# A change to a kernel

A Trainium2 kernel in raw Bass. Each change is traced through the code before it is run; then its result is given, and at the end why.

## The inputs

From the reference program:

~~~python
kernel_name = 'mk_seq_preln_d1_jaxref_r8_38cda3'
_drawn_inputs = setup_inputs
def setup_inputs(seed: int=0):
    np.random.seed(seed)
    _w = jnp.asarray
    def _L0_attn_setup():
        import jax, jax.numpy as jnp
        import numpy as np
        HEADS, D_MODEL, D_V = (16, 128, 64)
        D_K = D_MODEL // HEADS
        key = jax.random.key(seed)
        k1, k2, k3, k4, k5 = jax.random.split(key, 5)
        B, T = (2, 256)
        s = 1.0 / np.sqrt(D_MODEL)
        return {'x': jax.random.normal(k1, (B, T, D_MODEL), dtype=jnp.float32), 'Wq': jax.random.normal(k2, (D_MODEL, HEADS * D_K), dtype=jnp.float32) * s, 'Wk': jax.random.normal(k3, (D_MODEL, HEADS * D_K), dtype=jnp.float32) * s, 'Wv': jax.random.normal(k4, (D_MODEL, HEADS * D_V), dtype=jnp.float32) * s, 'Wo': jax.random.normal(k5, (HEADS * D_V, D_MODEL), dtype=jnp.float32) * (1.0 / np.sqrt(HEADS * D_V))}
    _L0_attn_in = _L0_attn_setup()
    def _L0_ffn_setup():
        import jax, jax.numpy as jnp
        import numpy as np
        NUM_EXPERTS = 8
        EXPERT_CAPACITY = 2.0
        key = jax.random.key(seed)
        k1, k2, k3, k4 = jax.random.split(key, 4)
        B, T, C, H, E = (4, 512, 128, 512, NUM_EXPERTS)
        x = jax.random.normal(k1, (B, T, C), jnp.float32)
        gate_w = jax.random.normal(k2, (C, E), jnp.float32) * 0.02
        w1 = jax.random.normal(k3, (E, C, H), jnp.float32) * 0.02
        w2 = jax.random.normal(k4, (E, H, C), jnp.float32) * 0.02
        return {'x': x, 'gate_w': gate_w, 'w1': w1, 'w2': w2}
    _L0_ffn_in = _L0_ffn_setup()
    _d = {'L0_attn_x': _L0_attn_in['x'], 'L0_attn_Wq': _L0_attn_in['Wq'], 'L0_attn_Wk': _L0_attn_in['Wk'], 'L0_attn_Wv': _L0_attn_in['Wv'], 'L0_attn_Wo': _L0_attn_in['Wo'], 'L0_ffn_gate_w': _L0_ffn_in['gate_w'], 'L0_ffn_w1': _L0_ffn_in['w1'], 'L0_ffn_w2': _L0_ffn_in['w2']}
    _x0 = _d['L0_attn_x']
    _d['L0_attn_x'] = jax.random.normal(jax.random.fold_in(jax.random.key(seed), 1), (16, 256, 128), dtype=_x0.dtype)
    del _x0
    return _d
def setup_inputs(seed=0):
    import zlib
    import numpy as np
    out = dict(_drawn_inputs(seed))
    spreads = {}
    factors = {'L0_ffn_gate_w': 5.358, 'L0_ffn_w1': 4.79, 'L0_ffn_w2': 4.711}
    for name, (base, spread) in spreads.items():
        noise = np.random.default_rng([zlib.crc32(name.encode()), seed]).standard_normal(out[name].shape)
        drawn = base * np.exp(spread * noise) if base else spread * noise
        out[name] = jnp.asarray(drawn.astype(out[name].dtype))
    for name, factor in factors.items():
        out[name] = (out[name] * factor).astype(out[name].dtype)
    return out
~~~

## The kernel

This version passes the check below. Parts that the changes do not touch are left out, as marked.

~~~python
import numpy as np
import concourse.bass as bass
from concourse import mybir
from contextlib import ExitStack
F32 = mybir.dt.float32
F32R = mybir.dt.float32r
BF16 = mybir.dt.bfloat16
U32 = mybir.dt.uint32
ALU = mybir.AluOpType
ACT = mybir.ActivationFunctionType
AX = mybir.AxisListType
P = 128
B, T, D = 16, 256, 128
TB = T // P
H, DK, DV = 16, 8, 64
HG = 4
G = H // HG
ROWS = P // HG
HALF = P // 2
UNITS = B * G
E, FF = 8, 512
CAP = 2 * T // E
HC = FF // P
EPS = 1e-5
MASKED = -1e30
RING = 2
# ... lines 27 to 30 left out
LAST = B - QB
# ... lines 32 to 42 left out
def has(index, n):
    return not isinstance(index, int) or 0 <= index < n
def await_count(engine, sem, count):
    if not isinstance(count, int) or count > 0:
        engine.wait_ge(sem, count)
def bcast(ap, axis, n):
    ap = ap.unsqueeze(axis)
    shape = list(ap.shape)
    shape[axis] = n
    return ap.broadcast_to(shape)
def f32(ap):
    return ap.bitcast(F32)
def block_kernel(nc, x, w_q, w_k, w_v, w_o, gate_w, w1, w2, out):
    x_tiles = x.rearrange("b (t p) d -> p (b t) d", p=P)
    out_tiles = out.rearrange("b (t p) d -> p (b t) d", p=P)
    with ExitStack() as ctx:
# ... lines 59 to 62 left out
        def sem(name):
            return ctx.enter_context(nc.semaphore(name))
        x_all = sb("x_all", [P, B * TB, D])
# ... lines 66 to 70 left out
        neg_half = sb("neg_half", [P, TB])
        eps_sb = sb("eps_sb", [P, TB])
        holds_wait = sb("holds_wait", [P, 1])
        holds_gelu = sb("holds_gelu", [P, 1])
        bn6 = sb("bn6", [P, TB, 6])
        mv1 = sb("mv1", [P, TB, 2])
        var1 = sb("var1", [P, TB])
        rstd1 = sb("rstd1", [P, TB])
        bn6b = sb("bn6b", [P, TB, 6])
        mv2 = sb("mv2", [P, TB, 2])
        var2 = sb("var2", [P, TB])
        rstd2 = sb("rstd2", [P, TB])
        neg_max = sb("neg_max", [P, RING, 2, HG])
        sums = sb("sums", [P, RING, 2, HG])
# ... lines 85 to 90 left out
        is_low = sb("is_low", [P, 2])
        hi_sign = sb("hi_sign", [P, 2])
# ... lines 93 to 106 left out
        with ExitStack() as early:
# ... lines 108 to 110 left out
            k_diag = [k_diag_even, sa("k_diag_odd", [P, G, HG, T], F32R)]
            qT = [sa(f"qT{r}", [P, G, T], F32R) for r in range(RING)]
# ... lines 113 to 117 left out
            wv_hi = sa("wv_hi", [P, H * DV], F32R)
            wv_lo = sa("wv_lo", [P, H * DV], F32R)
            qk_hi = sa("qk_hi", [P, 2, T], F32R)
            qk_lo = sa("qk_lo", [P, 2, T], F32R)
# ... lines 122 to 124 left out
            ident_bf = sa("ident_bf", [P, P], BF16)
            causal = sa("causal", [P, P], BF16)
# ... lines 127 to 131 left out
            wv_raw = sa("wv_raw", [P, H * DV])
            xT_hi = [sa(f"xT_hi{r}", [P, T], F32R) for r in range(RING)]
            xT_lo = [sa(f"xT_lo{r}", [P, T], F32R) for r in range(RING)]
            wqk_raw = sa("wqk_raw", [P, 2, H * DK])
            wqk_hi = sa("wqk_hi", [P, 2, H * DK], F32R)
            wqk_lo = sa("wqk_lo", [P, 2, H * DK], F32R)
            xn1 = sa("xn1", [P, TB, D])
# ... lines 139 to 150 left out
        q_rows = nc.dram_tensor("q_rows", [H, 4, DK, T], F32).ap()
        k_rows = nc.dram_tensor("k_rows", [H, 4, DK, T], F32).ap()
        tok_rows = nc.dram_tensor("tok_rows", [P, CAP], BF16).ap()
        s0_ps = ps("s0_ps", [P, HG, P])
        s1_ps = ps("s1_ps", [P, HG, T])
        t_ps = [ps(f"t_ps{r}", [P, 512]) for r in range(RING)]
        ctx_ps = ps("ctx_ps", [P, 2, T])
        misc_ps = [ps(f"misc_ps{r}", [P, 512]) for r in range(RING)]
        pick_ps = [misc_ps[0][:, :].rearrange("p (e s) -> p e s", e=E),
                   s0_ps[:, :, :].rearrange("p i (a s) -> p (i a) s", a=2)]
        h_ps = [s1_ps[:, 2 * r:2 * r + 2, :] for r in range(RING)]
        y_ps = t_ps[1][:, :].rearrange("p (q d) -> p q d", q=QB)
        side_ps = t_ps[0]
        out_ps = ctx_ps[:, :, :].rearrange("p t (a d) -> p t a d", a=2)
        last_out_ps = [to.rearrange("p (t a d) -> p t a d", t=TB, a=2)
                       for to in (misc_ps[0][:, :], s0_ps[:, :, :].rearrange("p i q -> p (i q)"),
                                  t_ps[0][:, :], misc_ps[1][:, :])]
        last_place = [half for part in (xin_hi[0], xin_lo[0]) for half in
                      (part[:, 0:EP, :, :].rearrange("p e q s -> p e (q s)"),
# ... lines 170 to 176 stand in the diff
            return out_ps if b < LAST else last_out_ps[b - LAST]
        def place_of(b):
# ... lines 179 to 185 stand in the diff
        consts2 = sem("consts2")
        zeroed = [sem(f"zeroed{r}") for r in range(RING)]
        halves = sem("halves")
        w_hi = sem("w_hi")
        w_lo = sem("w_lo")
        bn1_done = sem("bn1_done")
        stats1 = sem("stats1")
        var1_done = sem("var1_done")
        rstd1_done = sem("rstd1_done")
        xn1_ready = sem("xn1_ready")
        xT_done = sem("xT_done")
        xT_hi_done = sem("xT_hi_done")
        xT_ready = sem("xT_ready")
        qk_done = sem("qk_done")
# ... lines 200 to 210 stand in the diff
        v_ready = sem("v_ready")
        s0_done = sem("s0_done")
        s1_done = sem("s1_done")
        max0 = sem("max0")
        max1 = sem("max1")
        exp0 = sem("exp0")
        exp1 = sem("exp1")
        filled0 = sem("filled0")
# ... lines 219 to 271 left out
        QK_LOADS = 16 * (1 + HG)
        Q_HI, Q_LO = (0, q_rows, (0, 1)), (0, q_rows, (2, 3))
        K_HI, K_LO = (1, k_rows, (0, 2)), (1, k_rows, (1, 3))
        def store_rows(engine, source, rows):
            w, to, copies = rows
            for copy in copies:
                engine.dma_start(to[:, copy, :, :], f32(source[:, w, :])).then_inc(qk_stored, 16)
# ... lines 279 to 290 left out
        def _(sp):
            def load_x(i):
                part = slice(XPARTS[i] * TB, XPARTS[i + 1] * TB)
                sp.dma_start(x_all[:, part, :], x_tiles[:, part, :]).then_inc(x_loaded[i], 16)
            def load_rows(b, groups, loaded, heads=range(HG)):
                sp.dma_start(f32(qT[b % RING][:, groups, :]),
                             q_rows.rearrange("(j i) r d t -> (i r d) j t", j=G)[:, groups, :]).then_inc(loaded, 16)
                for i in heads:
                    sp.dma_start(f32(k_diag[b % RING][i * ROWS:(i + 1) * ROWS, groups, i, :]),
# ... lines 300 to 307 stand in the diff
                sp.wait_ge(qk_hi_done, b + 1)
                await_count(sp, qk_loaded, QK_LOADS * b)
                store_rows(sp, qk_hi, Q_HI)
                if b > 0:
# ... lines 312 to 322 stand in the diff
                else:
                    load_rows(b, slice(0, G), qk_loaded)
                if b == 1:
                    for i in range(2, len(XPARTS) - 1):
                        load_x(i)
                if b == 4:
                    sp.dma_start(w1_raw[:, :, :], w1.rearrange("e c h -> c e h")).then_inc(w1_loaded, 16)
                if b == 6:
                    sp.dma_start(w2_first[:, :, :, :], w2_parts[:, 0:EP, :, :]).then_inc(w2_loaded, 16)
            rows = tok_rows.rearrange("(b e) s -> b (e s)", e=E)
            def store_toks(p):
                part = slice(p * HALF, (p + 1) * HALF)
                sp.wait_ge(row_ready[p], 1)
                sp.dma_start(tok_rows[part, :], tok_row[:, :]).then_inc(row_stored, 16)
                sp.wait_ge(row_stored, 16 * (p + 1))
            def load_toks(i):
                await_count(sp, pick_ready, (i - 1) * LB)
# ... lines 340 to 346 stand in the diff
            load_toks(0)
            load_toks(1)
            sp.wait_ge(ctx_done, UNITS - G)
            sp.dma_start(w2_rest[:, :, :, :], w2_parts[:, EP:E, :, :]).then_inc(w2_loaded, 16)
# ... lines 351 to 355 left out
            with sp.Fori(0, B) as b:
                sp.wait_ge(out_ready, b + 1)
                sp.dma_start(out_tiles[:, bass.ds(b * TB, TB), :], x_all[:, bass.ds(b * TB, TB), :]).then_inc(stored, 16)
            sp.wait_ge(stored, 16 * B)
        @block.gpsimd
        def _(pool):
            nc.gpsimd.memset(ident[:, :], 0.0).then_inc(consts, 1)
            nc.gpsimd.memset(ident_bf[:, :], 0.0).then_inc(consts, 1)
            nc.gpsimd.memset(causal[:, :], 0.0).then_inc(consts, 1)
            nc.gpsimd.memset(neg_half[:, :], -0.5)
            nc.gpsimd.memset(eps_sb[:, :], EPS).then_inc(consts, 1)
# ... lines 367 to 372 left out
            def mask_shapes():
# ... lines 374 to 380 left out
                for a, base in ((0, -HALF), (1, HALF)):
                    nc.gpsimd.affine_select(out=low_rows_of[:, a, :], in_=low_rows_of[:, a, :], compare_op=ALU.not_equal,
                                            fill=1.0, base=base, pattern=[[-1, P]], channel_multiplier=1).then_inc(halves, 1)
                pool.wait_ge(halves, 3)
            def half_products():
                lower, upper = slice(0, HALF), slice(HALF, P)
                for rows, a in ((lower, 0), (upper, 1)):
                    nc.gpsimd.tensor_copy(half_masks[rows, 0, :], causal_halves[rows, a, :])
                    nc.gpsimd.tensor_copy(half_masks[rows, 1, :], causal_halves[rows, a, :])
                nc.gpsimd.tensor_copy(half_rows[lower, 0, :], ident_bf[lower, :])
                nc.gpsimd.tensor_copy(half_rows[upper, 0, :], low_rows_of[upper, 0, :])
                nc.gpsimd.tensor_copy(half_rows[lower, 1, :], low_rows_of[lower, 1, :])
                nc.gpsimd.tensor_copy(half_rows[upper, 1, :], ident_bf[upper, :]).then_inc(halves, 1)
                pool.wait_ge(halves, 4)
                for at in (HALF - 1, P - 1):
                    nc.gpsimd.affine_select(out=half_masks[:, 1, :], in_=half_masks[:, 1, :], compare_op=ALU.not_equal,
                                            fill=MASKED, base=-at, pattern=[[0, HALF]], channel_multiplier=1).then_inc(halves, 1)
                    nc.gpsimd.affine_select(out=half_rows[:, 1, lower], in_=half_rows[:, 1, lower], compare_op=ALU.not_equal,
                                            fill=1.0, base=-at, pattern=[[0, HALF]], channel_multiplier=1).then_inc(halves, 1)
                    nc.gpsimd.affine_select(out=half_rows[:, 1, upper], in_=half_rows[:, 1, upper], compare_op=ALU.not_equal,
                                            fill=0.0, base=-at, pattern=[[0, HALF]], channel_multiplier=1).then_inc(halves, 1)
                    pool.wait_ge(halves, 7 if at < HALF else 10)
            def norm1_scale(b):
                pool.wait_ge(stats1, b + 1)
# ... lines 405 to 410 stand in the diff
                pool.wait_ge(var2_done, b + 1)
                nc.gpsimd.tensor_tensor(rstd2[:, :], var2[:, :], neg_half[:, :], ALU.pow).then_inc(rstd2_done, 1)
            def split_w1(e):
                pool.wait_ge(w1_hi_done, e // 2 + 1)
                nc.gpsimd.tensor_tensor(w1_lo[:, e, :], w1_raw[:, e, :], f32(w1_hi[:, e, :]),
                                        ALU.subtract).then_inc(w1_ready, 1)
            def batch(b, par):
                for j in range(G):
                    u, r = b * G + j, j % RING
                    if j == 1 and has(b + 2, B):
                        norm1_scale(b + 2)
                    if j == 0 and has(b - 2, B):
                        norm_scale(b - 2)
                    if has(u, UNITS):
                        pool.wait_ge(inv0, u + 1)
                        await_count(pool, t_done, (u - 1) * 3)
                        nc.gpsimd.tensor_tensor(
                            probn[r][:, 0:HG * P].rearrange("p (i k) -> p i k", i=HG),
                            prob[r][:, 0:HG * P].rearrange("p (i k) -> p i k", i=HG),
                            bcast(inv[:, r, 0, :], 2, P), ALU.mult).then_inc(normed, 1)
                    if has(u, UNITS):
                        pool.wait_ge(inv1, u + 1)
                        nc.gpsimd.tensor_tensor(
                            probn[r][:, HG * P:].rearrange("p (i k) -> p i k", i=HG),
                            prob[r][:, HG * P:].rearrange("p (i k) -> p i k", i=HG),
                            bcast(inv[:, r, 1, :], 2, T), ALU.mult).then_inc(normed, 1)
# ... lines 437 to 446 stand in the diff
            nc.gpsimd.iota(tok_no[:, :], pattern=[[P, TB]], base=0, channel_multiplier=1,
                           allow_small_or_imprecise_dtypes=True).then_inc(numbered, 1)
            nc.gpsimd.iota(col_no[:, :], pattern=[[1, T]], base=0, channel_multiplier=0,
                           allow_small_or_imprecise_dtypes=True).then_inc(numbered, 1)
# ... lines 451 to 457 left out
            for m in range(B):
                parts = y_parts[m // QB % RING]
                pool.wait_ge(y_hi_ready, m + 1)
                nc.gpsimd.tensor_tensor(parts[:, :, m % EP, 1, :], y_sb[m % RING][:, :, :],
# ... lines 462 to 477 stand in the diff
                    nc.scalar.activation(own_w_hi[:, w, :].rearrange("p (i r d) -> p i r d", i=HG, r=4),
                                         bcast(f32(wqk_hi[:, w, 0:HG * DK]).rearrange("p (i d) -> p i d", i=HG), 2, 4),
                                         ACT.Copy).then_inc(own_w, 1)
            def split_norms(b, par, source=misc_ps[0]):
                act.wait_ge(xT_done, b + 1)
                nc.scalar.activation(xT_hi[par][:, :], source[:, 0:T], ACT.Copy).then_inc(xT_hi_done, 1)
            def split_qk(b):
                act.wait_ge(qk_done, b + 1)
# ... lines 486 to 491 stand in the diff
                nc.scalar.activation(v_sb[vb][:, q % 2, (q // 2) * 512:(q // 2 + 1) * 512],
                                     source[:, :], ACT.Copy).then_inc(v_ready, 1)
            def exps(r, block_, scores, keys, first, done):
                for i in range(HG):
                    last = nc.scalar.activation(
                        prob[r][:, first + i * keys:first + (i + 1) * keys], scores[:, i, :], ACT.Exp,
                        bias=neg_max[:, r, block_, i:i + 1], accum_out=sums[:, r, block_, i:i + 1])
                last.then_inc(done, 1)
            def copy_turned(w, rm):
                act.wait_ge(t_done, w * 3 + 1)
                await_count(act, ctx_done, w - 1)
                nc.scalar.activation(probT[rm][:, 0:512], t_ps[rm][:, :], ACT.Copy).then_inc(t_act, 1)
            def copy_turned_late(w, rm):
                act.wait_ge(t_done, w * 3 + 2)
                nc.scalar.activation(probT[rm][:, 512:1024], t_ps[1 - rm][:, :], ACT.Copy).then_inc(t_act, 1)
            def copy_xg(b):
                act.wait_ge(xn2_ready, b + 1)
                nc.scalar.activation(xg_hi[:, bass.ds(b * TB, TB), :], xn2[:, :, :], ACT.Copy).then_inc(xg_hi_done, 1)
            def split_w1(ep):
                pair = slice(2 * ep, 2 * ep + 2)
# ... lines 512 to 516 left out
            def weights(p):
# ... lines 518 to 539 left out
            def batch(b, par):
                for j in range(G):
                    u = b * G + j
                    r1, r2, rm = (j + 1) % RING, j % RING, (j + 1) % RING
                    if has(u + 1, UNITS):
                        act.wait_ge(max0, u + 2)
                        await_count(act, normed, u * 2)
                        exps(r1, 0, s0_ps, P, 0, exp0)
                    if j == 2 and has(b + 2, B):
                        split_norms(b + 2, par)
# ... lines 550 to 555 left out
                    if has(u + 1, UNITS):
                        act.wait_ge(max1, u + 2)
                        exps(r1, 1, s1_ps, T, HG * P, exp1)
# ... lines 559 to 562 left out
                    if has(u + 2, UNITS):
                        copy_values(u + 2, (j + 2) % G, par if j < 2 else 1 - par)
                    if j == 1 and has(b - 2, B):
                        copy_xg(b - 2)
                    if at(u, (41,)):
# ... lines 568 to 597 stand in the diff
            copy_turned_late(63, 1)
            copy_xin(3)
            nc.scalar.activation(holds_gelu[:, :], eps_sb[:, 0:1], ACT.Gelu)
            copy_xg(B - 2)
            for ep in range(len(W1_UNITS), EP):
                split_w1(ep)
            for n in range(B + 2):
# ... lines 605 to 607 left out
                if n < B:
# ... lines 609 to 613 left out
                    await_count(act, y_done, n - 1)
# ... lines 615 to 633 left out
        def _(dve):
            def norm_stats(src, bn, mv, bn_done, bn_count, stats_done):
                nc.vector.memset(holds_wait[:, :], 0.0)
                for tb in range(TB):
                    last = nc.vector.bn_stats(bn[:, tb, :], src(tb))
                last.then_inc(bn_done, 1)
                dve.wait_ge(bn_done, bn_count)
                nc.vector.memset(holds_wait[:, :], 0.0)
                for tb in range(TB):
                    last = nc.vector.bn_aggr(mv[:, tb, :], bn[:, tb, :])
                last.then_inc(stats_done, 1)
            def norm(dst, src, mv, rstd, done):
                for tb in range(TB):
                    last = nc.vector.tensor_scalar(dst[:, tb, :], src(tb), mv[:, tb, 0:1], rstd[:, tb:tb + 1],
                                                   ALU.subtract, ALU.mult)
                last.then_inc(done, 1)
            def split_qk_weights():
                dve.wait_ge(w_hi, 2)
                nc.vector.scalar_tensor_tensor(out=wqk_lo[:, 0, :], in0=wqk_raw[:, 0, :], scalar=DK ** -0.5,
                                               in1=f32(wqk_hi[:, 0, :]), op0=ALU.mult, op1=ALU.subtract).then_inc(w_lo, 1)
                nc.vector.tensor_tensor(wqk_lo[:, 1, :], wqk_raw[:, 1, :], f32(wqk_hi[:, 1, :]),
                                        ALU.subtract).then_inc(w_lo, 1)
            def sign_copies():
                dve.wait_ge(consts2, 1)
                for w, low in enumerate((ident[:, :].rearrange("p (a l c) -> p a l c", a=HG, l=2)[:, :, 1, :],
                                         ident[:, :].rearrange("p (a l c) -> p a l c", a=2 * HG, l=2)[:, :, 1, :])):
                    nc.vector.tensor_reduce(out=is_low[:, w:w + 1], in_=low, axis=AX.XY, op=ALU.add).then_inc(signs, 1)
                dve.wait_ge(signs, 2)
                nc.vector.tensor_scalar(hi_sign[:, :], is_low[:, :], -2.0, 1.0, ALU.mult, ALU.add).then_inc(signs, 1)
            def repeat_weights():
                dve.wait_ge(w_lo, 2)
                for w in range(2):
                    nc.vector.tensor_copy(own_w_lo[:, w, :].rearrange("p (i r d) -> p i r d", i=HG, r=4),
                                          bcast(wqk_lo[:, w, 0:HG * DK].rearrange("p (i d) -> p i d", i=HG), 2, 4)
                                          ).then_inc(own_w, 1)
# ... lines 669 to 691 stand in the diff
                norm(xn1, lambda tb: x_all[:, b * TB + tb, :], mv1, rstd1, xn1_ready)
            def split_norms(b, par, source=misc_ps[0]):
                dve.wait_ge(xT_hi_done, b + 1)
                nc.vector.tensor_tensor(xT_lo[par][:, :], source[:, 0:T], f32(xT_hi[par][:, :]),
                                        ALU.subtract).then_inc(xT_ready, 1)
            def split_qk(b):
                dve.wait_ge(qk_hi_done, b + 1)
                nc.vector.tensor_tensor(qk_lo[:, :, :], misc_ps[0][:, :].rearrange("p (a t) -> p a t", a=2),
                                        f32(qk_hi[:, :, :]), ALU.subtract).then_inc(qk_lo_done, 1)
            def add_x(b):
                tiles = bass.ds(b * TB, TB)
                dve.wait_ge(wo_done, (b + 1) * G)
                nc.vector.tensor_tensor(x_all[:, tiles, :], misc_ps[1][:, 0:T].rearrange("p (t d) -> p t d", t=TB),
                                        x_all[:, tiles, :], ALU.add).then_inc(x1_ready, 1)
            def norm2_stats(b):
                dve.wait_ge(x1_ready, b + 1)
                await_count(dve, rstd2_done, b)
                norm_stats(lambda tb: x_all[:, b * TB + tb, :], bn6b, mv2, bn2_done, b + 1, stats2)
            def norm2(b):
                dve.wait_ge(rstd2_done, b + 1)
                await_count(dve, x2T_done, b)
# ... lines 713 to 722 left out
            def split_xg(b):
                dve.wait_ge(xg_hi_done, b + 1)
                tiles = bass.ds(b * TB, TB)
# ... lines 726 to 781 left out
            def slots(p):
                dve.wait_ge(twiceT_done[p], 1)
                for to, at_ in ((slot_tok, T), (slot_prob, T + HALF)):
                    by_pair = side_ps[:, at_:at_ + HALF].rearrange("p (b ep h) -> p h ep b", b=PASS, h=2)
                    for half in range(2):
                        rows = slice(half * CAP, (half + 1) * CAP)
# ... lines 788 to 823 left out
            def add_out(b):
                tiles = slice(b * TB, (b + 1) * TB)
# ... lines 826 to 839 left out
            def batch(b, par):
                for j in range(G):
# ... lines 842 to 885 left out
                    if has(u + 2, UNITS):
                        dve.wait_ge(s0_done, u + 3)
                        nc.vector.tensor_reduce(out=neg_max[:, r2, 0, :], in_=s0_ps[:, :, :], axis=AX.X,
# ... lines 889 to 902 left out
                    if at(u, (63,)):
                        split_xin(0)
                        picks(3)
                        split_xin(1)
# ... lines 907 to 939 stand in the diff
            batches(dve, batch)
            copy_context(62, 0)
            split_xin(2)
            copy_turned(63, 1)
# ... lines 944 to 957 left out
            for n in range(B + 2):
# ... lines 959 to 1001 left out
                if has(b, LAST):
                    await_count(dve, out_done, b - 1)
# ... lines 1004 to 1007 left out
        def _(pe):
            pe.wait_ge(consts2, 3)
            def split_product(out_, w_h, w_l, x_h, x_l):
                nc.tensor.matmul(out_, w_h, x_h, start=True, stop=False)
                nc.tensor.matmul(out_, w_h, x_l, start=False, stop=False)
# ... lines 1013 to 1022 stand in the diff
                    last = nc.tensor.transpose(to[:, tb * P:(tb + 1) * P], xn1[:, tb, :], ident[:, :])
                last.then_inc(xT_done, 1)
            def queries_keys(xb):
                for w in range(2):
                    last = split_product(misc_ps[0][:, w * T:(w + 1) * T], wqk_hi[:, w, :], wqk_lo[:, w, :],
                                         xT_hi[xb][:, :], xT_lo[xb][:, :])
                last.then_inc(qk_done, 1)
            def values(q, xb, to=misc_ps[0]):
                toks = slice((q % 2) * P, (q % 2 + 1) * P)
                cols = slice((q // 2) * 512, (q // 2 + 1) * 512)
                split_product(to[:, :], xT_hi[xb][:, toks], xT_lo[xb][:, toks],
                              wv_hi[:, cols], wv_lo[:, cols]).then_inc(v_done, 1)
# ... lines 1035 to 1051 stand in the diff
                q0 = probn[rm][:, 0:HG * P].rearrange("p (i k) -> p i k", i=HG)
                q1 = probn[rm][:, HG * P:].rearrange("p (i k) -> p i k", i=HG)
                for f in range(2):
                    await_count(pe, *((t_act, w * 2) if f == 0 else (t_dve, w)))
                    t = t_ps[rm if f == 0 else 1 - rm][:, :].rearrange("p (i q) -> p i q", i=2)
                    for i in range(2):
# ... lines 1058 to 1060 left out
            def turn_last(w, rm):
                pe.wait_ge(t_act, w * 2 + 1)
                q1 = probn[rm][:, HG * P:].rearrange("p (i k) -> p i k", i=HG)
                t = t_ps[rm][:, :].rearrange("p (i q) -> p i q", i=HG)
# ... lines 1065 to 1067 left out
            def contexts(w, g, vb, r):
                pe.wait_ge(t_act, w * 2 + 2)
                pe.wait_ge(t_dve, w + 1)
                pe.wait_ge(v_ready, w - g + 2 * (g // 2) + 2)
                await_count(pe, ctx_ready, w)
# ... lines 1073 to 1156 left out
            def out_product(b, pairs):
                for tb in range(TB):
                    for ep in pairs:
                        last = nc.tensor.matmul(out_ps_of(b)[:, tb, :, :], place_of(b)[:, ep, tb * P:(tb + 1) * P],
                                                y_parts[b // QB % RING][:, b % QB, ep, :, :],
                                                start=(ep == 0 and (b < LAST or tb == 0)), stop=(ep == EP - 1),
                                                skip_group_check=b >= LAST)
                return last
            def batch(b, par):
                for j in range(G):
# ... lines 1167 to 1190 left out
                    if j == 1 and has(b - 2, B):
                        pe.wait_ge(xn2_ready, b - 1)
                        pe.wait_ge(v_ready, u + 2 if has(u + 1, UNITS) else UNITS)
                        await_count(pe, gate_ready, b - 2 if has(b - 3, B) else 0)
                        turn_norms(b - 2, misc_ps[0])
                    if has(u - 3, UNITS):
                        w, g = u - 3, (j - 3) % G
                        pe.wait_ge(ctx_ready, w + 1)
                        if g == 0:
                            await_count(pe, x1_ready, b)
                        if isinstance(u, int) and w == 0:
                            pe.wait_ge(wo_loaded, 32)
                        project(w, g, rm)
                    if has(u - 1, UNITS):
                        turn_last(u - 1, rm)
                    if at(u, (62,)):
                        gather(0)
# ... lines 1208 to 1213 stand in the diff
                        if at(u, (0,)):
                            pe.wait_ge(qk_lo_done, 2)
                        if at(u, (44,)):
                            pe.wait_ge(rounds[0], 1)
                        if j == 0:
                            await_count(pe, gate_ready, b - 2 if has(b - 3, B) else 0)
                        if j == 1:
                            await_count(pe, x2T_ready, b - 1 if has(b - 2, B) else 0)
                        if j == 2 and has(b + 2, B):
                            pe.wait_ge(xT_ready, b + 3)
# ... lines 1224 to 1257 stand in the diff
            contexts(62, 2, 1, 0)
            pe.wait_ge(ctx_ready, 62)
            project(61, 1, 1)
            turn_last(63, 1)
# ... lines 1262 to 1346 left out
~~~

## The check

Each version is built for the chip and then run in the instruction-level simulator with its race detector on. The run must end, and the outputs must be finite and agree with the reference within bounds. A version can fail by a data race, a semaphore race, a deadlock, NaN or inf, wrong values, a read of memory that it has not written, or a refusal by the build. The simulator fills memory that was never written with NaN and refuses most reads of bytes that still belong to an earlier tile. The race detector takes semaphore waits and drains, with what follows from them, as order. Queue order serves between TensorE's matmuls and transposes, except in the row-tile case below; on another engine it does not order a compute instruction's write after an earlier compute instruction's read, whatever the distance. It also counts as data races, when nothing orders them, two engines on one PSUM bank and 32-partition quadrant, reads included; two matmuls from different row tiles of one tiling mode into one bank and quadrant; and two Pool instructions in which different Q7 cores both read or both write the same 16 partitions, the cores being counted from each operand's start partition. A wait on an engine's compute instruction covers its earlier compute instructions. Most reads of SBUF or PSUM bytes last written under another tensor's name are refused, padding included.

## Change 1, to the kernel above

~~~diff
--- before.py
+++ after.py
@@ -170,7 +170,7 @@
                        part[:, EP:E, :, :].rearrange("p e q s -> p e (q s)"))]
         own_w_hi, own_w_lo = [k_diag[1][:, 0, k, :].rearrange("p (w c) -> p w c", w=2) for k in range(2)]
         own_hi = k_diag[1][:, 0, 2:4, :]
-        own_ps = misc_ps[1][:, :].rearrange("p (w t) -> p w t", w=2)
+        own_ps = [misc_ps[1][:, 0:T], t_ps[0][:, 0:T]]
         def w2_of(e):
             return w2_first[:, e, :, :] if e < EP else w2_rest[:, e - EP, :, :]
         def out_ps_of(b):
@@ -179,7 +179,7 @@
             return place[b % RING][:, :, :] if b < LAST else last_place[b - LAST]
         XPARTS = (0, 1, 4, 8, 12, 16)
         x_loaded = [sem(f"x_loaded{i}") for i in range(len(XPARTS) - 1)]
-        wqk_loaded = sem("wqk_loaded")
+        wqk_loaded = [sem(f"wqk_loaded{w}") for w in range(2)]
         wv_loaded = sem("wv_loaded")
         wo_loaded = sem("wo_loaded")
         consts = sem("consts")
@@ -200,11 +200,12 @@
         qk_hi_done = sem("qk_hi_done")
         qk_lo_done = sem("qk_lo_done")
         qk_stored = sem("qk_stored")
-        zeroed_own = sem("zeroed_own")
         signs = sem("signs")
         own_w = sem("own_w")
+        wv_lo_done = sem("wv_lo_done")
         own_done = sem("own_done")
-        own_hi_done = sem("own_hi_done")
+        own_q_hi_done = sem("own_q_hi_done")
+        own_k_hi_done = sem("own_k_hi_done")
         own_ready = sem("own_ready")
         qk_loaded = sem("qk_loaded")
         v_done = sem("v_done")
@@ -300,8 +301,9 @@
                                  k_rows.rearrange("(j i) r d t -> i (r d) j t", j=G)[i][:, groups, :]).then_inc(loaded, 16)
             w2_parts = w2.rearrange("e (k p) c -> p e k c", p=P)
             load_x(0)
+            sp.dma_start(wqk_raw[:, 1, :], w_k).then_inc(wqk_loaded[1], 16)
+            load_x(1)
             sp.dma_start(wv_raw[:, :], w_v).then_inc(wv_loaded, 16)
-            load_x(1)
             sp.dma_start(wo_sb[:, :, :], w_o.rearrange("(c p) n -> p c n", p=P)).then_inc(wo_loaded, 16)
             sp.dma_start(gate_sb[:, :], gate_w).then_inc(wo_loaded, 16)
             for b in range(B):
@@ -312,11 +314,10 @@
                     store_rows(sp, qk_hi, K_HI)
                 sp.wait_ge(qk_lo_done, b + 1)
                 store_rows(sp, qk_lo, Q_LO)
-                if b > 0:
-                    store_rows(sp, qk_lo, K_LO)
+                store_rows(sp, qk_lo, K_LO)
                 sp.wait_ge(qk_stored, QK_STORES * (b + 1))
                 if b < RING:
-                    sp.wait_ge(zeroed[b], 3 + b)
+                    sp.wait_ge(zeroed[b], G)
                 await_count(sp, s1_done, G * (b - 1))
                 if b == 0:
                     load_rows(b, slice(1, G), qk_loaded, range(2))
@@ -340,7 +341,7 @@
                 if i < RING:
                     sp.wait_ge(qk_done, B)
                     sp.wait_ge(xT_done, B)
-                    sp.wait_ge(w_lo, 3)
+                    sp.wait_ge(wv_lo_done, 1)
                 sp.dma_start(toks[i % RING][:, :, :],
                              bcast(rows[i * LB:(i + 1) * LB, :], 0, P)).then_inc(toks_loaded[i], 16)
             store_toks(0)
@@ -405,6 +406,14 @@
                 nc.gpsimd.tensor_tensor(var1[:, :], mv1[:, :, 1], eps_sb[:, :], ALU.add).then_inc(var1_done, 1)
                 pool.wait_ge(var1_done, b + 1)
                 nc.gpsimd.tensor_tensor(rstd1[:, :], var1[:, :], neg_half[:, :], ALU.pow).then_inc(rstd1_done, 1)
+            def first_scale():
+                pool.wait_ge(var1_done, 1)
+                nc.gpsimd.tensor_tensor(rstd1[:, :], var1[:, :], neg_half[:, :], ALU.pow).then_inc(rstd1_done, 1)
+            def second_scale():
+                pool.wait_ge(stats1, 2)
+                nc.gpsimd.tensor_tensor(var2[:, :], mv2[:, :, 1], eps_sb[:, :], ALU.add).then_inc(var1_done, 1)
+                pool.wait_ge(var1_done, 2)
+                nc.gpsimd.tensor_tensor(rstd2[:, :], var2[:, :], neg_half[:, :], ALU.pow).then_inc(rstd1_done, 1)
             def norm_scale(b):
                 pool.wait_ge(stats2, b + 1)
                 nc.gpsimd.tensor_tensor(var2[:, :], mv2[:, :, 1], eps_sb[:, :], ALU.add).then_inc(var2_done, 1)
@@ -437,10 +446,13 @@
                     if at(u, SPLIT_UNITS):
                         split_w1(u - SPLIT_UNITS[0])
             mask_shapes()
-            norm1_scale(0)
+            first_scale()
             pool.wait_ge(rstd1_done, 1)
+            second_scale()
+            pool.wait_ge(rstd1_done, 2)
             half_products()
-            norm1_scale(1)
+            pool.wait_ge(w_hi, 3)
+            nc.gpsimd.tensor_tensor(wv_lo[:, :], wv_raw[:, :], f32(wv_hi[:, :]), ALU.subtract).then_inc(wv_lo_done, 1)
             for j in range(1, G):
                 nc.gpsimd.tensor_scalar(k_diag[1][:, j, :, :].rearrange("p i t -> p (i t)"),
                                         eps_sb[:, 0:1].broadcast_to([P, HG * T]), 0.0, None, ALU.mult).then_inc(zeroed[1], 1)
@@ -462,16 +474,15 @@
                                         f32(parts[:, :, m % EP, 0, :]), ALU.subtract).then_inc(y_lo_ready, 1)
         @block.scalar
         def _(act):
-            act.dma_start(wqk_raw[:, 0, :], w_q).then_inc(wqk_loaded, 16)
-            act.dma_start(wqk_raw[:, 1, :], w_k).then_inc(wqk_loaded, 16)
-            act.wait_ge(wqk_loaded, 32)
-            for w in range(2):
-                nc.scalar.activation(wqk_hi[:, w, :], wqk_raw[:, w, :], ACT.Copy,
-                                     scale=(DK ** -0.5 if w == 0 else 1.0)).then_inc(w_hi, 1)
-            def zero_keys(r, j, done):
+            def zero_keys(r, j):
                 act.wait_ge(consts, 4)
                 nc.scalar.activation(k_diag[r][:, j, :, :].rearrange("p i t -> p (i t)"),
-                                     eps_sb[:, 0:1].broadcast_to([P, HG * T]), ACT.Copy, scale=0.0).then_inc(done, 1)
+                                     eps_sb[:, 0:1].broadcast_to([P, HG * T]), ACT.Copy, scale=0.0).then_inc(zeroed[r], 1)
+            def split_qk_weights():
+                for w in range(2):
+                    act.wait_ge(wqk_loaded[w], 16)
+                    nc.scalar.activation(wqk_hi[:, w, :], wqk_raw[:, w, :], ACT.Copy,
+                                         scale=(DK ** -0.5 if w == 0 else 1.0)).then_inc(w_hi, 1)
             def repeat_weights():
                 act.wait_ge(w_hi, 2)
                 for w in range(2):
@@ -486,6 +497,10 @@
                 await_count(act, qk_stored, QK_STORES * b)
                 nc.scalar.activation(qk_hi[:, :, :], misc_ps[0][:, :].rearrange("p (a t) -> p a t", a=2),
                                      ACT.Copy).then_inc(qk_hi_done, 1)
+            def split_own_keys():
+                act.wait_ge(own_done, 2)
+                act.wait_ge(signs, 3)
+                nc.scalar.activation(own_hi[:, 1, :], own_ps[1], ACT.Copy, scale=hi_sign[:, 1:2]).then_inc(own_k_hi_done, 1)
             def copy_values(w, q, vb, source=misc_ps[0]):
                 act.wait_ge(v_done, w + 1)
                 await_count(act, ctx_done, w - q - G)
@@ -568,30 +583,31 @@
                         weights(0)
                     if at(u, W1_UNITS):
                         split_w1(u - W1_UNITS[0])
+            act.dma_start(wqk_raw[:, 0, :], w_q).then_inc(wqk_loaded[0], 16)
+            zero_keys(0, 1)
+            zero_keys(0, 2)
+            split_qk_weights()
             repeat_weights()
-            split_norms(0, 0)
-            zero_keys(0, 0, zeroed_own)
+            split_norms(0, 0, t_ps[1])
             act.wait_ge(wv_loaded, 16)
             nc.scalar.activation(wv_hi[:, :], wv_raw[:, :], ACT.Copy).then_inc(w_hi, 1)
+            split_own_keys()
             split_qk(0)
             act.wait_ge(qk_hi_done, 1)
             store_rows(act, qk_hi, K_HI)
-            act.wait_ge(qk_lo_done, 1)
-            store_rows(act, qk_lo, K_LO)
-            zero_keys(0, 3, zeroed[0])
-            split_norms(1, 1, misc_ps[1])
             act.wait_ge(max0, 1)
             exps(0, 0, s0_ps, P, 0, exp0)
+            act.wait_ge(max1, 1)
+            exps(0, 1, s1_ps, T, HG * P, exp1)
+            copy_values(0, 0, 0, misc_ps[1])
+            copy_values(1, 1, 0, t_ps[0])
             act.wait_ge(qk_stored, QK_STORES)
-            act.wait_ge(zeroed[0], 3)
+            act.wait_ge(zeroed[0], G)
             for i in range(2, HG):
                 act.dma_start(f32(k_diag[0][i * ROWS:(i + 1) * ROWS, 1:G, i, :]),
                               k_rows.rearrange("(j i) r d t -> i (r d) j t", j=G)[i][:, 1:G, :]).then_inc(qk_loaded, 16)
-            copy_values(0, 0, 0)
-            act.wait_ge(max1, 1)
-            exps(0, 1, s1_ps, T, HG * P, exp1)
+            split_norms(1, 1, t_ps[1])
             split_qk(1)
-            copy_values(1, 1, 0, misc_ps[1])
             batches(act, batch)
             copy_turned(63, 1)
             copy_xin(2)
@@ -669,23 +685,24 @@
             def split_own():
                 dve.wait_ge(own_done, 1)
                 dve.wait_ge(signs, 3)
-                for w in range(2):
-                    nc.vector.tensor_scalar(own_hi[:, w, :], own_ps[:, w, :], hi_sign[:, w:w + 1], None,
-                                            ALU.mult).then_inc(own_hi_done, 1)
-                dve.wait_ge(own_hi_done, 2)
-                dve.wait_ge(zeroed_own, 1)
-                nc.vector.scalar_tensor_tensor(out=qT[0][:, 0, :], in0=own_ps[:, 0, :], scalar=is_low[:, 0:1],
+                nc.vector.tensor_scalar(own_hi[:, 0, :], own_ps[0], hi_sign[:, 0:1], None, ALU.mult).then_inc(own_q_hi_done, 1)
+                dve.wait_ge(own_q_hi_done, 1)
+                nc.vector.scalar_tensor_tensor(out=qT[0][:, 0, :], in0=own_ps[0], scalar=is_low[:, 0:1],
                                                in1=f32(own_hi[:, 0, :]), op0=ALU.mult, op1=ALU.add)
-                for i in range(HG):
-                    rows = slice(i * ROWS, (i + 1) * ROWS)
-                    last = nc.vector.scalar_tensor_tensor(out=k_diag[0][rows, 0, i, :], in0=own_ps[rows, 1, :],
-                                                          scalar=is_low[rows, 1:2], in1=f32(own_hi[rows, 1, :]),
-                                                          op0=ALU.mult, op1=ALU.add)
-                last.then_inc(own_ready, 1)
+                dve.wait_ge(own_k_hi_done, 1)
+                nc.vector.scalar_tensor_tensor(out=own_hi[:, 1, :], in0=own_ps[1], scalar=is_low[:, 1:2],
+                                               in1=f32(own_hi[:, 1, :]), op0=ALU.mult, op1=ALU.add).then_inc(own_ready, 1)
             def zero_keys(r, j):
                 dve.wait_ge(consts, 4)
                 nc.vector.tensor_scalar(k_diag[r][:, j, :, :].rearrange("p i t -> p (i t)"),
                                         eps_sb[:, 0:1].broadcast_to([P, HG * T]), 0.0, None, ALU.mult).then_inc(zeroed[r], 1)
+            def first_var():
+                dve.wait_ge(stats1, 1)
+                nc.vector.tensor_scalar(var1[:, :], mv1[:, :, 1], EPS, None, ALU.add).then_inc(var1_done, 1)
+            def second_norm():
+                dve.wait_ge(rstd1_done, 2)
+                dve.wait_ge(xT_done, 1)
+                norm(xn1, lambda tb: x_all[:, TB + tb, :], mv2, rstd2, xn1_ready)
             def norm1(b):
                 dve.wait_ge(rstd1_done, b + 1)
                 await_count(dve, xT_done, b)
@@ -907,33 +924,32 @@
                     if has(u + 1, UNITS):
                         dve.wait_ge(exp1, u + 2)
                         nc.vector.reciprocal(inv[:, r1, 1, :], sums[:, r1, 1, :]).then_inc(inv1, 1)
+            zero_keys(0, 3)
             sign_copies()
+            zero_keys(0, 0)
             dve.wait_ge(x_loaded[0], 16)
             norm_stats(lambda tb: x_all[:, tb, :], bn6, mv1, bn1_done, 1, stats1)
+            first_var()
+            dve.wait_ge(x_loaded[1], 16)
+            norm_stats(lambda tb: x_all[:, TB + tb, :], bn6b, mv2, bn1_done, 2, stats1)
             norm1(0)
             split_qk_weights()
             repeat_weights()
-            split_norms(0, 0)
-            dve.wait_ge(x_loaded[1], 16)
-            norm_stats(lambda tb: x_all[:, TB + tb, :], bn6, mv1, bn1_done, 2, stats1)
-            zero_keys(0, 1)
-            zero_keys(0, 2)
+            split_norms(0, 0, t_ps[1])
+            split_own()
             split_qk(0)
-            split_own()
-            norm1(1)
             dve.wait_ge(s0_done, 1)
             nc.vector.tensor_reduce(out=neg_max[:, 0, 0, :], in_=s0_ps[:, :, :], axis=AX.X, op=ALU.max, negate=True).then_inc(max0, 1)
-            dve.wait_ge(w_hi, 3)
-            nc.vector.tensor_tensor(wv_lo[:, :], wv_raw[:, :], f32(wv_hi[:, :]), ALU.subtract).then_inc(w_lo, 1)
-            split_norms(1, 1, misc_ps[1])
             dve.wait_ge(s1_done, 1)
             nc.vector.tensor_reduce(out=neg_max[:, 0, 1, :], in_=s1_ps[:, :, :], axis=AX.X, op=ALU.max, negate=True).then_inc(max1, 1)
             dve.wait_ge(exp0, 1)
             nc.vector.reciprocal(inv[:, 0, 0, :], sums[:, 0, 0, :]).then_inc(inv0, 1)
             nc.vector.tensor_copy(s0_ps[:, :, :], bcast(causal[:, :], 1, HG)).then_inc(filled0, 1)
-            zero_keys(1, 0)
+            second_norm()
             dve.wait_ge(exp1, 1)
             nc.vector.reciprocal(inv[:, 0, 1, :], sums[:, 0, 1, :]).then_inc(inv1, 1)
+            zero_keys(1, 0)
+            split_norms(1, 1, t_ps[1])
             dve.wait_ge(s0_done, 2)
             nc.vector.tensor_reduce(out=neg_max[:, 1, 0, :], in_=s0_ps[:, :, :], axis=AX.X, op=ALU.max, negate=True).then_inc(max0, 1)
             split_qk(1)
@@ -1013,10 +1029,12 @@
                 return nc.tensor.matmul(out_, w_l, x_h, start=False, stop=True)
             def own_queries_keys():
                 pe.wait_ge(own_w, 4)
+                for weights in (own_w_hi, own_w_lo):
+                    for w in range(2):
+                        nc.tensor.matmul(own_ps[w], weights[:, w, :], xT_hi[0][:, :], start=weights is own_w_hi, stop=False)
+                pe.wait_ge(xT_ready, 1)
                 for w in range(2):
-                    last = split_product(own_ps[:, w, :], own_w_hi[:, w, :], own_w_lo[:, w, :],
-                                         xT_hi[0][:, :], xT_lo[0][:, :])
-                last.then_inc(own_done, 1)
+                    nc.tensor.matmul(own_ps[w], own_w_hi[:, w, :], xT_lo[0][:, :], start=False, stop=True).then_inc(own_done, 1)
             def turn_first_norms(b, to=misc_ps[0]):
                 pe.wait_ge(xn1_ready, b + 1)
                 for tb in range(TB):
@@ -1035,17 +1053,30 @@
             def first_scores(q, kb):
                 nc.tensor.matmul(s0_ps[:, :, :], qT[kb][:, q, 0:P], k_diag[kb][:, q, :, 0:P], start=False, stop=True,
                                  skip_group_check=True).then_inc(s0_done, 1)
-            def second_scores(q, kb):
-                tiles = ((slice(0, HALF), 0), (slice(HALF, P), 2))
+            tiles = ((slice(0, HALF), 0), (slice(HALF, P), 2))
+            def mask_second():
                 for half in range(2):
                     cols = slice(P + half * HALF, P + (half + 1) * HALF)
                     for rows, i in tiles:
                         nc.tensor.matmul(s1_ps[:, i:i + 2, cols], half_rows[rows, half, :],
                                          bcast(half_masks[rows, half, :], 1, 2),
                                          start=(half == 0), stop=False, skip_group_check=True)
+            def second_scores(q, kb):
+                mask_second()
                 for rows, i in tiles:
                     last = nc.tensor.matmul(s1_ps[:, i:i + 2, :], qT[kb][rows, q, P:T], k_diag[kb][rows, q, i:i + 2, :],
                                             start=False, stop=True, skip_group_check=True)
+                last.then_inc(s1_done, 1)
+            def own_scores():
+                for i in range(HG):
+                    rows = slice(i * ROWS, (i + 1) * ROWS)
+                    last = nc.tensor.matmul(s0_ps[:, i, :], qT[0][rows, 0, 0:P], own_hi[rows, 1, 0:P], start=False, stop=True,
+                                            skip_group_check=True)
+                last.then_inc(s0_done, 1)
+                for i in range(HG):
+                    rows = slice(i * ROWS, (i + 1) * ROWS)
+                    last = nc.tensor.matmul(s1_ps[:, i, :], qT[0][rows, 0, P:T], own_hi[rows, 1, :], start=False, stop=True,
+                                            skip_group_check=True)
                 last.then_inc(s1_done, 1)
             def turn(w, rm):
                 pe.wait_ge(normed, w * 2 + 2)
@@ -1208,6 +1239,11 @@
                     if at(u, (63,)):
                         gather(1)
                     if has(u + 2, UNITS):
+                        if j == 2:
+                            pe.wait_ge(qk_loaded, QK_LOADS * (b + 2))
+                        await_count(pe, filled0, u + 2)
+                        first_scores((j + 2) % G, par if j < 2 else 1 - par)
+                    if has(u + 2, UNITS):
                         w, q = u + 2, (j + 2) % G
                         xb = par if j < 2 else 1 - par
                         await_count(pe, v_ready, w)
@@ -1224,34 +1260,28 @@
                         if j == 3 and has(b + 2, B):
                             pe.wait_ge(qk_lo_done, b + 3)
                         values(q, xb)
-                    if has(u + 2, UNITS):
-                        if j == 2:
-                            pe.wait_ge(qk_loaded, QK_LOADS * (b + 2))
-                        await_count(pe, filled0, u + 2)
-                        first_scores((j + 2) % G, par if j < 2 else 1 - par)
-            turn_first_norms(0)
+            turn_first_norms(0, t_ps[1])
+            nc.tensor.matmul(s0_ps[:, :, :], ident_bf[:, :], bcast(causal[:, :], 1, HG), start=True, stop=True)
+            pe.wait_ge(xT_hi_done, 1)
+            own_queries_keys()
             pe.wait_ge(w_hi, 2)
             pe.wait_ge(w_lo, 2)
-            pe.wait_ge(xT_ready, 1)
             queries_keys(0)
-            own_queries_keys()
-            nc.tensor.matmul(s0_ps[:, :, :], ident_bf[:, :], bcast(causal[:, :], 1, HG), start=True, stop=True)
+            pe.wait_ge(halves, 10)
+            mask_second()
             pe.wait_ge(own_ready, 1)
-            first_scores(0, 0)
-            pe.wait_ge(halves, 10)
-            second_scores(0, 0)
-            turn_first_norms(1, misc_ps[1])
+            own_scores()
             pe.wait_ge(w_hi, 3)
-            pe.wait_ge(w_lo, 3)
-            pe.wait_ge(qk_lo_done, 1)
-            values(0, 0)
-            pe.wait_ge(xT_ready, 2)
-            values(1, 0, misc_ps[1])
-            pe.wait_ge(v_ready, 1)
-            queries_keys(1)
+            pe.wait_ge(wv_lo_done, 1)
+            values(0, 0, misc_ps[1])
+            values(1, 0, t_ps[0])
             pe.wait_ge(qk_loaded, QK_LOADS)
             pe.wait_ge(filled0, 1)
             first_scores(1, 0)
+            turn_first_norms(1, t_ps[1])
+            pe.wait_ge(xT_ready, 2)
+            pe.wait_ge(qk_lo_done, 1)
+            queries_keys(1)
             batches(pe, batch)
             turn(63, 1)
             gather(2)
~~~

### Trace

1. The diff in order.
   - `own_ps` becomes two views, `misc_ps[1][:, 0:T]` and `t_ps[0][:, 0:T]`.
   - `wqk_loaded` becomes two semaphores. `zeroed_own` goes. `wv_lo_done`, `own_q_hi_done` and `own_k_hi_done` arrive.
   - SP loads w_k, and stores K_LO for b=0 too. Its zero wait becomes `zeroed[b] >= G`, and `load_toks` waits `wv_lo_done`.
   - Pool gets `first_scale`, `second_scale` (mv2, var2, rstd2) and the `wv_lo` subtraction.
   - ACT gets a function for the weight split, `split_own_keys`, two `zero_keys` and a new prologue order.
   - DVE gets a new `split_own` that leaves keys in `own_hi[:, 1, :]`, plus `first_var`, `second_norm` and a new prologue order.
   - PE reorders the own products, splits off `mask_second`, adds `own_scores` into s0_ps and s1_ps, moves `first_scores` ahead of the values in `batch`, and reorders its prologue.

2. Do the own products keep their accumulation groups apart? The `own_w_hi` matmuls have `start=True` for w=0 in misc_ps[1] and w=1 in t_ps[0]. `own_w_lo` and the `xT_lo` product follow with `start=False`. Each group has its own bank, so neither start clears the other's bits. PE waits `own_w >= 4` (two increments from ACT, two from DVE), `xT_hi_done >= 1`, then `xT_ready >= 1`. Both operands are in place.

3. Can DVE read `own_ps[0]` while PE still writes that bank? DVE waits `own_done >= 1`, the increment of w=0's final matmul; of the own products, PE then writes only the one in t_ps[0]. ACT waits `own_done >= 2` for t_ps[0]. DVE's read of t_ps[0] follows `own_k_hi_done`, so it does not overlap ACT's. Closed by those waits.

4. Statistics: does `var1_done` mix its incrementers? `first_var` on DVE makes 1, and Pool's `first_scale` waits for 1 before Pool's own increment to 2 in `second_scale`. Pool's `stats1 >= 2` follows DVE's second statistics. DVE's `norm1(0)` waits `rstd1_done >= 1`, and `second_norm` waits 2. Later, `norm1_scale(2)` waits `stats1 >= 3` and increments to 3. Counts agree.

5. Zeroing: ACT clears (0,1) and (0,2); DVE clears (0,3) and (0,0). That is 4 = G on `zeroed[0]`, which SP and ACT await before loading rows. For r=1, Pool does j=1..3 and DVE does j=0, also 4. DVE's `zero_keys(1, 0)` overwrites `own_hi` and the own weights; it follows DVE's `s1_done >= 1`, which on TensorE comes after the own products and is attached to the last own score. For the other own scores, the Trainium skill's TensorE page says MATMULs complete in program order, though the check stated here excludes row tiles from queue order.

6. Is there a cyclic wait in the prologue? PE: `xn1_ready 1`, then `own_w 4`, `w_lo 2`, `halves 10`, `own_ready 1`. ACT gives `w_hi 2`, its own_w and `xT_hi_done`. DVE gives w_lo, its own_w and `xT_ready` before `split_own`. ACT's `split_own_keys` precedes `split_qk(0)`, and needs only `own_done 2` and `signs 3`. DVE's `qk_hi_done 1` is needed after `split_own`. SP's `qk_stored` needs K_HI from ACT, issued before ACT waits for max0. Pool's `halves` needs nothing from PE. `wv_lo_done` needs `w_hi 3`, which ACT reaches after `split_norms(0)`. No cycle is visible.

7. Bank reuse: `values(0, 0, misc_ps[1])` and `values(1, 0, t_ps[0])` follow `own_ready 1`, after every reader of both `own_ps` banks. `turn_first_norms(1, t_ps[1])` waits `xn1_ready 2`, produced on DVE after its `split_norms(0)`, which itself waited for ACT's `xT_hi_done`. `queries_keys(1)` waits `qk_lo_done 1` for misc_ps[0]. At u=0, `values` awaits `v_ready 2`, which covers ACT's reads of misc_ps[1] and t_ps[0] before unit 1 turns. These close.

8. `own_scores` by hand. ROWS = 128/4 = 32, so i = 0, 1, 2, 3 uses partitions 0:32, 32:64, 64:96, 96:128 of both `qT[0]` and `own_hi`. The contraction is 32 rows, hence four row tiles of the 32-row mode. The output `s0_ps[:, i, :]` is [128, 128] fp32, 512 B at offsets 0, 512, 1024 and 1536, on all four quadrants. s0_ps is 4·128·4 = 2048 B, one bank.

9. Does anything order i=0 against i=1 in that bank? The loop is
   `last = nc.tensor.matmul(s0_ps[:, i, :], qT[0][rows, 0, 0:P], own_hi[rows, 1, 0:P], ...)`
   with only the last one incrementing `s0_done`. No PE wait stands between the four. The check says queue order does not serve across row tiles, and that two matmuls from different row tiles of one mode into one bank and quadrant race. Disjoint columns do not help: the Trainium skill's PSUM page says different row tiles may not access the same bank at the same time, and reports the collision between row tiles of one tiling mode. So i=0 and i=1 conflict on each quadrant.

10. Could s1_ps escape? `s1_ps[:, i, :]` is 1024 B, so i=0,1 share its first bank and i=2,3 its second. Rows 0:32 and 32:64 meet in the first bank, 64:96 and 96:128 in the second: the same conflict. `mask_second` and `second_scores` differ here. Their tiles are rows 0:64 to i=0:2 and rows 64:128 to i=2:4, one 64-row tile per bank. The former first unit used a full 128-row `first_scores` for s0_ps, a single row tile.

11. Are values sound otherwise? The block-diagonal zeros made a 128-row product per head equal to a 32-row product, so the narrowed contraction is arithmetically equivalent. `own_hi[:, 1, :]` holds the combined keys after DVE's in-place step, and PE waits `own_ready 1`. s0_ps was seeded by the causal matmul with `start=True`, s1_ps by `mask_second`. No wrong value follows from the plan itself.

12. Moving `first_scores` ahead of `values` in `batch` keeps its `filled0` wait, and its `qk_loaded` wait at j=2. It stays a full-row product. No fault appears.

13. Weighing: synchronisation between engines closes where printed. The four adjacent 32-row matmuls into the s0_ps bank have no order between them on any schedule, and the s1_ps ones repeat this. No deadlock or unwritten read precedes them in the printed lines. The forecast is a data race reported at `own_scores`, s0_ps first.

Verdict before the run: it fails with a data race (chance of passing: 6 in 100).

### Result

The version failed with a data race.

~~~text
PsumBankConflict: PSUM bank conflict (core 0): PE WRITE(s0_ps) and the earlier PE WRITE(s0_ps) both use PSUM bank 0, partitions 0-31, and nothing orders them: the earlier instruction is PE instruction #20 and engine PE is only synchronized with PE instructions through #9. PSUM collision: two Tensor Engine matmuls from different row tiles (stationary operands at SBUF partitions 0 and 32, tiling mode 32x128) write the same PSUM bank quadrant (partitions 0-127 and 0-127) without ordering. The PE array runs different row tiles of one tiling mode concurrently; on trn2 this is NRT error 1004 (PSUM_COLLISION) at 4 or more fp32 columns per matmul and silently wrong sums at 1-2 columns.
Prior Instruction I-4185 :  PE Matmult wait:S[own_ready]>=1 out=[dt.float32@s0_ps_set:[[512, 128], [1, 128]]] in=[dt.float32r@k_diag_odd_set+768:[[4096, 32], [1, 128]], dt.float32r@qT0_set:[[1024, 32], [1, 128]]] start_tensor_calc=False stop_tensor_calc=True tile_size=(32, 128) tile_position=(0, 0) 
Current Instruction I-4186 :  PE Matmult out=[dt.float32@s0_ps_set+128:[[512, 128], [1, 128]]] in=[dt.float32r@k_diag_odd_set+131840:[[4096, 32], [1, 128]], dt.float32r@qT0_set+32768:[[1024, 32], [1, 128]]] start_tensor_calc=False stop_tensor_calc=True tile_size=(32, 128) tile_position=(32, 0) 
~~~

## Trying a fix

Steps 8 to 10 found this fault. I-4185 and I-4186 are heads 0 and 1 of the s0_ps loop in `own_scores`, on rows 0 and 32, mode 32x128, PSUM bank 0. A repair must complete each head before the next starts; both s1_ps banks need the same.

~~~diff
--- before.py
+++ after.py
@@ -208,4 +208,5 @@
         own_k_hi_done = sem("own_k_hi_done")
         own_ready = sem("own_ready")
+        own_scored = sem("own_scored")
         qk_loaded = sem("qk_loaded")
         v_done = sem("v_done")
@@ -1071,11 +1072,19 @@
                 for i in range(HG):
                     rows = slice(i * ROWS, (i + 1) * ROWS)
+                    if i > 0:
+                        pe.wait_ge(own_scored, i)
                     last = nc.tensor.matmul(s0_ps[:, i, :], qT[0][rows, 0, 0:P], own_hi[rows, 1, 0:P], start=False, stop=True,
                                             skip_group_check=True)
+                    if i < HG - 1:
+                        last.then_inc(own_scored, 1)
                 last.then_inc(s0_done, 1)
                 for i in range(HG):
                     rows = slice(i * ROWS, (i + 1) * ROWS)
+                    if i > 0:
+                        pe.wait_ge(own_scored, HG - 1 + i)
                     last = nc.tensor.matmul(s1_ps[:, i, :], qT[0][rows, 0, P:T], own_hi[rows, 1, :], start=False, stop=True,
                                             skip_group_check=True)
+                    if i < HG - 1:
+                        last.then_inc(own_scored, 1)
                 last.then_inc(s1_done, 1)
             def turn(w, rm):
~~~

Heads 0 to 2 raise `own_scored` to 1, 2, 3 for s0_ps and to 4, 5, 6 for s1_ps, and each following head waits for its predecessor. The waits also cover `mask_second`. The last heads still raise `s0_done` and `s1_done` once. Each wait has its increment earlier on PE, so no cycle arises. The remaining risk is a second fault in the reordered prologue or in left-out lines that the first race hid; a pass is more likely than not. Chance of passing: 75 in 100.

The patched version passed the check.

The pass confirms that the chained `own_scored` waits close the fault; the patched version was not run on a chip. They cure it and give up the overlap of the heads. Head 2's `s1_ps` wait on head 1 is more than needed: they use different banks. "A repair must complete each head before the next starts" is too strong: one 128-row product against block-diagonal keys, as before the change, would also do, and heads that write different banks need no order. No run tested the `s1_ps` waits alone.

## Why change 1 failed

The deciding rule is in the check and the Trainium skill's PSUM page: different row tiles of one tiling mode may not write one bank and quadrant at once, and TensorE queue order does not serve between them. Before the change, `first_scores(0, 0)` was one 128-row matmul, and `second_scores(0, 0)` used two 64-row tiles, one per `s1_ps` bank. A chip would be harmed: that page gives error 1004 at 4 or more fp32 columns.

The trace in hindsight. The verdict before the run was right. Steps 8 and 9 decided it, and they hold. Step 10's second conflict, in the two `s1_ps` banks, was not reported because the run stopped at `s0_ps`. Step 5 left open whether `zero_keys(1, 0)` is ordered after every PE read of `own_hi`. The check settles it for both versions: a wait on an engine's compute instruction covers its earlier compute instructions, so DVE's wait for `s1_done` covers every own score. The exclusion of row tiles from queue order concerns two TensorE instructions, not a wait on another engine. Step 7's claim about unit 1's turns rests partly on left-out lines of `batch`. The pass covers the simulator's view of the waits checked in steps 2 to 7, which the patch left as they were.

To carry over. When a full-row matmul against a block-diagonal operand is replaced by per-head matmuls on partition slices, list each slice's start partition as a row tile and check that different row tiles of one tiling mode do not write the same PSUM bank and quadrant without a wait or an explicit drain between them.
